# Startup schedule of the first layer: when the weight rows for the continuous fields are loaded and multiplied

A Trainium2 kernel in raw Bass, reviewed for correctness before it was run.

## The reference

~~~python
import numpy as np
import jax
import jax.numpy as jnp
def _softmax(x, axis=-1):
    return jax.nn.softmax(x, axis=axis)
def _gelu(x):
    return jax.nn.gelu(x, approximate=True)
def _silu(x):
    return jax.nn.silu(x)
def _sigmoid(x):
    return jax.nn.sigmoid(x)
def _layernorm(x, axis=-1, eps=1e-05):
    m = jnp.mean(x, axis=axis, keepdims=True)
    v = jnp.var(x, axis=axis, keepdims=True)
    return (x - m) / jnp.sqrt(v + eps)
def _scatter_add(tgt, idx, src, axis=0):
    return tgt.at[idx].add(src)
def _segment_sum(src, seg, n):
    return jax.ops.segment_sum(src, seg, n)
kernel_name = 'mk_rec_standalone_d1_rec_r8_0d7084'
def setup_inputs(seed: int=0):
    np.random.seed(seed)
    _w = jnp.asarray
    def _rec_inputs():
        import jax
        import jax.numpy as jnp
        _rk = jax.random.key(seed)
        r_conts = jax.random.uniform(jax.random.fold_in(_rk, 1), (2048, 13), jnp.float32, 0.0, 1)
        r_cates = jnp.stack([jax.random.randint(jax.random.fold_in(jax.random.fold_in(_rk, 2), 0), (2048,), 2, 12500, jnp.int32), jax.random.randint(jax.random.fold_in(jax.random.fold_in(_rk, 2), 1), (2048,), 1, 99999, jnp.int32), jax.random.randint(jax.random.fold_in(jax.random.fold_in(_rk, 2), 2), (2048,), 0, 12500, jnp.int32), jax.random.randint(jax.random.fold_in(jax.random.fold_in(_rk, 2), 3), (2048,), 5, 12500, jnp.int32), jax.random.randint(jax.random.fold_in(jax.random.fold_in(_rk, 2), 4), (2048,), 20, 99993, jnp.int32), jax.random.randint(jax.random.fold_in(jax.random.fold_in(_rk, 2), 5), (2048,), 0, 99993, jnp.int32), jax.random.randint(jax.random.fold_in(jax.random.fold_in(_rk, 2), 6), (2048,), 2, 99999, jnp.int32), jax.random.randint(jax.random.fold_in(jax.random.fold_in(_rk, 2), 7), (2048,), 2, 99995, jnp.int32), jax.random.randint(jax.random.fold_in(jax.random.fold_in(_rk, 2), 8), (2048,), 0, 99999, jnp.int32), jax.random.randint(jax.random.fold_in(jax.random.fold_in(_rk, 2), 9), (2048,), 2, 99986, jnp.int32), jax.random.randint(jax.random.fold_in(jax.random.fold_in(_rk, 2), 10), (2048,), 4, 99999, jnp.int32), jax.random.randint(jax.random.fold_in(jax.random.fold_in(_rk, 2), 11), (2048,), 15, 99999, jnp.int32), jax.random.randint(jax.random.fold_in(jax.random.fold_in(_rk, 2), 12), (2048,), 0, 99989, jnp.int32), jax.random.randint(jax.random.fold_in(jax.random.fold_in(_rk, 2), 13), (2048,), 5, 99990, jnp.int32), jax.random.randint(jax.random.fold_in(jax.random.fold_in(_rk, 2), 14), (2048,), 2, 99996, jnp.int32), jax.random.randint(jax.random.fold_in(jax.random.fold_in(_rk, 2), 15), (2048,), 3, 99994, jnp.int32), jax.random.randint(jax.random.fold_in(jax.random.fold_in(_rk, 2), 16), (2048,), 0, 99998, jnp.int32), jax.random.randint(jax.random.fold_in(jax.random.fold_in(_rk, 2), 17), (2048,), 13, 99998, jnp.int32), jax.random.randint(jax.random.fold_in(jax.random.fold_in(_rk, 2), 18), (2048,), 10, 12498, jnp.int32), jax.random.randint(jax.random.fold_in(jax.random.fold_in(_rk, 2), 19), (2048,), 0, 99999, jnp.int32), jax.random.randint(jax.random.fold_in(jax.random.fold_in(_rk, 2), 20), (2048,), 0, 99995, jnp.int32), jax.random.randint(jax.random.fold_in(jax.random.fold_in(_rk, 2), 21), (2048,), 1, 99998, jnp.int32), jax.random.randint(jax.random.fold_in(jax.random.fold_in(_rk, 2), 22), (2048,), 1, 99997, jnp.int32), jax.random.randint(jax.random.fold_in(jax.random.fold_in(_rk, 2), 23), (2048,), 2, 99989, jnp.int32), jax.random.randint(jax.random.fold_in(jax.random.fold_in(_rk, 2), 24), (2048,), 6, 12500, jnp.int32), jax.random.randint(jax.random.fold_in(jax.random.fold_in(_rk, 2), 25), (2048,), 2, 99995, jnp.int32)], axis=1)
        return (r_conts, r_cates)
    r_conts, r_cates = _rec_inputs()
    def _L0_rec_setup():
        import jax, jax.numpy as jnp
        import numpy as np
        CONT_FIELD = 13
        CATE_FIELD = 26
        VOCAB = 12500
        EMB_DIM = 64
        HIDDEN = [1024, 1024]
        B = 2048
        N_FIELDS = CONT_FIELD + CATE_FIELD
        COMB = N_FIELDS * (N_FIELDS - 1) // 2
        FIRST = EMB_DIM * N_FIELDS + COMB
        _ROWS, _COLS = np.triu_indices(N_FIELDS, k=1)
        ROWS = jnp.asarray(_ROWS)
        COLS = jnp.asarray(_COLS)
        def _layernorm(x, g, b, eps=1e-05):
            mu = jnp.mean(x, axis=-1, keepdims=True)
            var = jnp.mean((x - mu) ** 2, axis=-1, keepdims=True)
            return (x - mu) * jax.lax.rsqrt(var + eps) * g + b
        key = jax.random.key(seed)
        ks = jax.random.split(key, 12)
        a = np.square(3.0 / (CATE_FIELD * EMB_DIM))
        inp = {'conts': jax.random.uniform(ks[0], (B, CONT_FIELD), dtype=jnp.float32), 'cates': jax.random.randint(ks[1], (B, CATE_FIELD), 0, VOCAB), 'combs': jax.random.normal(ks[2], (B, COMB), dtype=jnp.float32), 'emb_table': jax.random.uniform(ks[3], (VOCAB, EMB_DIM), minval=-a, maxval=a, dtype=jnp.float32), 'W1': jax.random.normal(ks[4], (FIRST, HIDDEN[0]), dtype=jnp.float32) * (6.0 / (FIRST + HIDDEN[0])) ** 0.5, 'b1': jnp.zeros((HIDDEN[0],), jnp.float32), 'ln1_g': jnp.ones((HIDDEN[0],), jnp.float32), 'ln1_b': jnp.zeros((HIDDEN[0],), jnp.float32), 'W2': jax.random.normal(ks[5], (HIDDEN[0], HIDDEN[1]), dtype=jnp.float32) * (6.0 / (HIDDEN[0] + HIDDEN[1])) ** 0.5, 'b2': jnp.zeros((HIDDEN[1],), jnp.float32), 'ln2_g': jnp.ones((HIDDEN[1],), jnp.float32), 'ln2_b': jnp.zeros((HIDDEN[1],), jnp.float32), 'Wout': jax.random.normal(ks[6], (HIDDEN[1], 1), dtype=jnp.float32) * (6.0 / (HIDDEN[1] + 1)) ** 0.5, 'bout': jnp.zeros((1,), jnp.float32)}
        return inp
    _L0_rec_all = _L0_rec_setup()
    _L0_rec_in = {k: v for k, v in _L0_rec_all.items() if k in ('combs', 'emb_table', 'W1', 'b1', 'ln1_g', 'ln1_b', 'W2', 'b2', 'ln2_g', 'ln2_b', 'Wout', 'bout')}
    del _L0_rec_all
    return {'r_conts': r_conts, 'r_cates': r_cates, 'L0_rec_combs': _L0_rec_in['combs'], 'L0_rec_emb_table': _L0_rec_in['emb_table'], 'L0_rec_W1': _L0_rec_in['W1'], 'L0_rec_b1': _L0_rec_in['b1'], 'L0_rec_ln1_g': _L0_rec_in['ln1_g'], 'L0_rec_ln1_b': _L0_rec_in['ln1_b'], 'L0_rec_W2': _L0_rec_in['W2'], 'L0_rec_b2': _L0_rec_in['b2'], 'L0_rec_ln2_g': _L0_rec_in['ln2_g'], 'L0_rec_ln2_b': _L0_rec_in['ln2_b'], 'L0_rec_Wout': _L0_rec_in['Wout'], 'L0_rec_bout': _L0_rec_in['bout']}
def reference(r_conts, r_cates, L0_rec_combs, L0_rec_emb_table, L0_rec_W1, L0_rec_b1, L0_rec_ln1_g, L0_rec_ln1_b, L0_rec_W2, L0_rec_b2, L0_rec_ln2_g, L0_rec_ln2_b, L0_rec_Wout, L0_rec_bout):
    import jax
    import jax.numpy as jnp
    def _L0_rec_ref(conts, cates, combs, emb_table, W1, b1, ln1_g, ln1_b, W2, b2, ln2_g, ln2_b, Wout, bout):
        import jax, jax.numpy as jnp
        import numpy as np
        CONT_FIELD = 13
        CATE_FIELD = 26
        VOCAB = 12500
        EMB_DIM = 64
        HIDDEN = [1024, 1024]
        B = 2048
        N_FIELDS = CONT_FIELD + CATE_FIELD
        COMB = N_FIELDS * (N_FIELDS - 1) // 2
        FIRST = EMB_DIM * N_FIELDS + COMB
        _ROWS, _COLS = np.triu_indices(N_FIELDS, k=1)
        ROWS = jnp.asarray(_ROWS)
        COLS = jnp.asarray(_COLS)
        def _layernorm(x, g, b, eps=1e-05):
            mu = jnp.mean(x, axis=-1, keepdims=True)
            var = jnp.mean((x - mu) ** 2, axis=-1, keepdims=True)
            return (x - mu) * jax.lax.rsqrt(var + eps) * g + b
        cont_emb = emb_table[:CONT_FIELD][None, :, :] * conts[:, :, None]
        cate_emb = emb_table[cates]
        cc = jnp.concatenate([cont_emb, cate_emb], axis=1)
        gram = jnp.einsum('bfd,bgd->bfg', cc, cc)
        pairs = gram[:, ROWS, COLS]
        X = jnp.concatenate([cont_emb.reshape(cc.shape[0], -1), cate_emb.reshape(cc.shape[0], -1), pairs], axis=1)
        X = jax.nn.relu(_layernorm(X @ W1 + b1, ln1_g, ln1_b))
        X = jax.nn.relu(_layernorm(X @ W2 + b2, ln2_g, ln2_b))
        logit = jax.nn.sigmoid(X @ Wout + bout)
        return logit
    y = _L0_rec_ref(r_conts, r_cates, L0_rec_combs, L0_rec_emb_table, L0_rec_W1, L0_rec_b1, L0_rec_ln1_g, L0_rec_ln1_b, L0_rec_W2, L0_rec_b2, L0_rec_ln2_g, L0_rec_ln2_b, L0_rec_Wout, L0_rec_bout)
    return y
_drawn_inputs = setup_inputs
def setup_inputs(seed=0):
    import zlib
    import numpy as np
    out = dict(_drawn_inputs(seed))
    spreads = {'L0_rec_b1': (0.0, 0.1),
     'L0_rec_ln1_g': (1.0, 0.6),
     'L0_rec_ln1_b': (0.0, 2.0),
     'L0_rec_b2': (0.0, 0.589),
     'L0_rec_ln2_g': (1.0, 0.2),
     'L0_rec_ln2_b': (0.0, 0.35)}
    factors = {'r_conts': 64.0, 'L0_rec_emb_table': 64.0, 'L0_rec_W1': 64.0}
    for name, (base, spread) in spreads.items():
        noise = np.random.default_rng([zlib.crc32(name.encode()), seed]).standard_normal(out[name].shape)
        drawn = base * np.exp(spread * noise) if base else spread * noise
        out[name] = jnp.asarray(drawn.astype(out[name].dtype))
    for name, factor in factors.items():
        out[name] = (out[name] * factor).astype(out[name].dtype)
    return out
~~~

## The kernel before

This version passed the check below.

Parts that the change does not touch are left out, as marked.

~~~python
from contextlib import ExitStack
import numpy as np
import concourse.bass as bass
from concourse import mybir
F32 = mybir.dt.float32
F32R = mybir.dt.float32r
I32 = mybir.dt.int32
U32 = mybir.dt.uint32
ALU = mybir.AluOpType
ACT = mybir.ActivationFunctionType
P = 128
BATCH = 2048
TILES = BATCH // P
CONT = 13
CATE = 26
FIELDS = CONT + CATE
DIM = 64
VOCAB = 12500
HID = 1024
HALF = HID // 2
EPS = 1e-5
PAIR_ROW0 = FIELDS * DIM
EK = CATE * DIM // P
CC = CONT * CATE
NN = CONT * (CONT - 1) // 2
CONT_AT = CC + NN
FT = 3
PART = CONT_AT + CONT + 1 - FT * P
PART_PAD = 59
PACKED = FT * P + PART_PAD
V_AT = CONT_AT - FT * P
CATE_PAIRS = CATE * (CATE - 1) // 2
NF = 6
FK = 1
KT = EK + NF
K2 = HID // P
W2_AT = 4
W2_EARLY = 3
Y_PART = 2
Y_PARTS = K2 // Y_PART
GROUPS = ((0, 4), (4, 7), (7, 10), (10, 13))
NG = len(GROUPS)
SAMPLES = 4
QUAD = 32
E_ROWS = QUAD - CATE
E_LOW = CONT - E_ROWS
E_COLS = CONT + E_LOW
E_SLOTS = E_COLS // SAMPLES
MOVE = CATE + E_SLOTS
WIDE = MOVE * SAMPLES
STEPS = P // SAMPLES // 2
X_PARTS = ((0, 7), (7, 10), (10, 13))
XN = len(X_PARTS)
FILLS = 4
PER_FILL = STEPS // FILLS
V_TILES = (CONT + 1) // 2
V_FIRST = (V_TILES - 1, 0, 1, 2)
V_BEHIND = {3: 3, 6: 4, 9: 5}
V_LAST = 5
IN_FLIGHT = 4
STEADY = (0, "own 1", 1, 2, 3, "factor prev", 4, "own 2", "late prev", 13, 14, "own 3", 5, 15, 16, 17, 18, 6, 7,
          "gram 0", 8, "gram 1", 9, "gram 2", 10, "gram 3", 11, "next 0", 12)
FIRST = (0, 1, 2, 3, "own 1", 4, 5, 6, "v 4", "own 2", 7, 8, "v 5", "own 3", 9, 10, "gram 0", "gram 1", 11,
         "gram 2", "gram 3", "next 0", 12)
SECOND = (0, 1, 2, 3, "factor prev", "own 1", "late prev", 13, 4, 14, 5, 15, 6, "own 2", 16, 17, 18, 7, "own 3", 8, 9,
          "gram 0", 10, "gram 1", "gram 2", "gram 3", 11, "next 0", 12)
LAST = (0, "own 1", 1, 2, 3, "factor prev", 4, "own 2", "late prev", 13, 14, "own 3", 15, 16, 17, 18, 5, 6,
        "gram 0", 7, "gram 1", 8, "gram 2", "gram 3", 9, 10, 11, "factor", 12)
EMB_WAIT = {a: g + 1 for g, (a, b) in enumerate(GROUPS)}
def cont_at(i):
    return i * (FIELDS - 1) - i * (i - 1) // 2
def cate_at(f):
    return f * (CATE - 1) - f * (f - 1) // 2
def nn_at(i):
    return i * (CONT - 1) - i * (i - 1) // 2
def feature_tiles():
    cate0 = PAIR_ROW0 + CONT_AT
    return [(s, PAIR_ROW0 + P * s) for s in range(FT)] + [(FT + 1, cate0), (FT + 2, cate0 + P)]
def mixed_tile():
    left = CATE_PAIRS - 2 * P
    even, row = left // 16 * 16, PAIR_ROW0 + CONT_AT + 2 * P
    return [(0, CONT_AT - FT * P, PAIR_ROW0 + FT * P), (PART_PAD, even, row),
            (PART_PAD + even, left - even, row + even)]
def feature_rows():
    return np.zeros((P, FK), np.int32)
def build(nc, conts, cates, emb, W1, b1, g1, be1, W2, b2, g2, be2, Wout, bout, rows, out):
    h1_dram = nc.dram_tensor("h1_scratch", (P, TILES, HID), F32, kind="Internal").ap()
    with ExitStack() as memory:
        def sb(name, shape, dt=F32, ctx=memory):
            return ctx.enter_context(nc.sbuf_tensor(name, shape, dt))
        def sem(name):
            return memory.enter_context(nc.semaphore(name))
        raw = ExitStack()
        raw_hi = [sb(f"raw_hi{k}", [P, HID], F32, raw) for k in range(KT)]
        raw_lo = [sb(f"raw_lo{k}", [P, HID], F32, raw) for k in range(KT)]
        spare = sb("spare", [P, 2 * STEPS * P], F32, raw)
        cc_dots, cc_rows = [sb(name, [P, NF * P], F32, raw)[:, 0:E_COLS * QUAD].rearrange("p (e b) -> p e b", b=QUAD)
                            for name in ("cc_dots", "cc_rows")]
        raw.close()
        w1_hi = sb("w1_hi", [P, KT, HID], F32R)
        w1_lo = sb("w1_lo", [P, KT, HID], F32R)
        g_still = sb("g_still", [P, P, QUAD], F32R)
        f_slots = sb("f_slots", [P, 2, NF, P], F32R)
        g_move = sb("g_move", [P, MOVE, P], F32R)
        x_hl = sb("x_hl", [P, 2, EK, P], F32R)
        xb = sb("xb", [P, CATE * DIM])
        dots = sb("dots", [P, CATE, QUAD])
        chosen = dots[:, :, :].rearrange("p g b -> p (g b)")[:, 0:CATE_PAIRS]
        parts = dots[:, EK:CATE, :].rearrange("p g b -> p (g b)")
        vbd = parts[:, 0:V_TILES * CONT].rearrange("p (n i) -> p n i", i=CONT)
        e_cols = parts[:, 128:128 + E_COLS]
        e_low = parts[:, 160:160 + 4 * SAMPLES]
        feats = sb("feats", [P, PACKED])
        h1_row = sb("h1_row", [P, HID])
        pairs = h1_row[:, 0:CATE * QUAD].rearrange("p (g b) -> p g b", b=QUAD)
        conts_sb = sb("conts_sb", [P, TILES * CONT])
        c1 = sb("c1", [P, CONT])
        idx_all = sb("idx_all", [P, TILES * CATE], U32)
        idx = sb("idx", [P, 2, CATE], U32)
        rows_sb = sb("rows_sb", [P, FK], U32)
        ee_bc = sb("ee_bc", [P, NN])
        ident = sb("ident", [P, P])
        small = sb("small", [P, 4 * 4])
        bn = small[:, 0:12].rearrange("p (h s) -> p h s", h=2)
        mv = small[:, 12:14]
        bout_bc = small[:, 14:15]
        st = sb("st", [P, 8])
        logit = sb("logit", [P, TILES])
        prob = sb("prob", [P, TILES])
        g1_col = sb("g1_col", [P, K2])
        be1_col = sb("be1_col", [P, K2])
        spare_at = [0]
        def lent(n):
            spare_at[0] += n
            return spare[:, spare_at[0] - n:spare_at[0]]
        cates_sb = lent(TILES * CATE).bitcast(I32)
        cates_f = lent(TILES * CATE)
        shift = lent(TILES * CATE)
        eT = lent(CONT)
        ee = lent(NN)[0:DIM, :]
        ones = lent(P)[0:DIM, :]
        e13 = lent(2 * DIM)[0:CONT, :].rearrange("p (a d) -> p a d", a=2)
        y_hi = w1_hi[:, 0:2, :].rearrange("p a (k b) -> p a k b", k=K2)
        y_lo = w1_lo[:, 0:2, :].rearrange("p a (k b) -> p a k b", k=K2)
        h1 = raw_hi[2:4]
        y = raw_lo[2][:, :].rearrange("p (k b) -> p k b", k=K2)
        h2 = raw_lo[3][:, :]
        w2_hi, w2_lo = w1_hi[:, W2_AT:W2_AT + K2, :], w1_lo[:, W2_AT:W2_AT + K2, :]
        n2 = raw_lo[12:14]
        a2 = raw_lo[14:16]
        r2 = raw_lo[16][:, :]
        b2_bc, g2_bc, be2_bc, wout_bc = [raw_hi[k][:, :] for k in range(12, 16)]
        def pb(name):
            return memory.enter_context(nc.psum_tensor(name, [P, 2, HALF], F32))
        acc = [pb("acc0"), pb("acc1")]
        tr = pb("tr")
        gr = pb("gr")
        cates_in = sem("cates_in")
        conts_in = sem("conts_in")
        e13_in = sem("e13_in")
        rows_in = sem("rows_in")
        idx_step = sem("idx_step")
        idx_done = sem("idx_done")
        ident_ready = sem("ident_ready")
        w1_in = [sem(f"w1_in{k}") for k in range(KT)]
        w1_pad = sem("w1_pad")
        v_rows_in = [sem(f"v_rows_in{n}") for n in range(V_TILES)]
        b1_in = sem("b1_in")
        v_in = sem("v_in")
        w1_rounded = sem("w1_rounded")
        w1_split = sem("w1_split")
        v_done = sem("v_done")
        eT_ready = sem("eT_ready")
        setup = sem("setup")
        vbd_ready = sem("vbd_ready")
        s_ready = sem("s_ready")
        setup_done = sem("setup_done")
        gathered = [sem(f"gathered{g}") for g in range(NG)]
        trans_ready = sem("trans_ready")
        ts_hi = sem("ts_hi")
        ts_lo = sem("ts_lo")
        conts_done = sem("conts_done")
        cc_turned = sem("cc_turned")
        cc_whole = sem("cc_whole")
        feat_done = sem("feat_done")
        f_trans = sem("f_trans")
        f_hi = sem("f_hi")
        f_lo = sem("f_lo")
        gram_ready = sem("gram_ready")
        xg_hi = sem("xg_hi")
        xg_lo = sem("xg_lo")
        taken_act = sem("taken_act")
        taken_dve = sem("taken_dve")
        chosen_done = sem("chosen_done")
        pairs_done = sem("pairs_done")
        l_trans = sem("l_trans")
        late_hi = sem("late_hi")
        late_lo = sem("late_lo")
        tail_hi = sem("tail_hi")
        tail_lo = sem("tail_lo")
        acc_ready = sem("acc_ready")
        w1_free = sem("w1_free")
        ln = sem("ln")
        sqrt_done = sem("sqrt_done")
        norm_act = sem("norm_act")
        norm_dve = sem("norm_dve")
        h1_out = sem("h1_out")
        w2_in = [sem(f"w2_in{k}") for k in range(K2)]
        w2_hi_done = sem("w2_hi_done")
        w2_done = sem("w2_done")
        g1_in = sem("g1_in")
        par_in = sem("par_in")
        h1_in = [sem("h1_in0"), sem("h1_in1")]
        t2_ready = sem("t2_ready")
        y_ready = sem("y_ready")
        y_hi_done = sem("y_hi_done")
        y_split = sem("y_split")
        acc2_ready = sem("acc2_ready")
        first_half = sem("first_half")
        half_sum = sem("half_sum")
        h2_done = sem("h2_done")
        n2_ready = sem("n2_ready")
        a2_mul = sem("a2_mul")
        a2_ready = sem("a2_ready")
        logit_done = sem("logit_done")
        prob_done = sem("prob_done")
        out_done = sem("out_done")
        passed = sem("passed")
        LN_STEPS = 8
        def at(x):
            return slice(x, x + 1) if isinstance(x, int) else bass.ds(x, 1)
        block = memory.enter_context(nc.Block())
        def stands_alone(eng):
            eng.sem_inc(passed, 1)
        def t_bank(g):
            return (tr[:, 0, :], gr[:, 1, :])[g % 2]
        def gram_part(q, s):
            banks = (gr, tr)[q % 2][QUAD * s:QUAD * (s + 1), :, 0:PER_FILL * WIDE]
            return banks.rearrange("p u (c g s) -> p s u c g", c=PER_FILL, s=SAMPLES)[:, s, :, :, 0:CATE]
        def cc_part(q, half):
            at = slice(half * P // 2, (half + 1) * P // 2)
            banks = (gr, tr)[q % 2][at, :, 0:PER_FILL * WIDE].rearrange("p u (c w) -> p u c w", c=PER_FILL)
            to = cc_dots[at, :, :].rearrange("p e (u j) -> p u j e", u=2)
            return to[:, :, PER_FILL * q:PER_FILL * (q + 1), :], banks[:, :, :, SAMPLES * CATE:WIDE]
        def dots_part(q, s):
            to = dots[QUAD * s:QUAD * (s + 1), :, :].rearrange("p g (u j) -> p u j g", u=2)
            return to[:, :, PER_FILL * q:PER_FILL * (q + 1), :]
        def still_to(h, a, b, of):
            return g_still[DIM * h:DIM * (h + 1), :, of + 2 * a:2 * b:2].rearrange("p (j s) f -> p s j f", s=SAMPLES)
        def still_from(a, b, of):
            return x_hl[DIM * of:DIM * (of + 1), 0, a:b, :].rearrange("p k (s j) -> p s j k", s=SAMPLES)
        def still_psum(g, of):
            a, b = GROUPS[g]
            bank = t_bank(g)[DIM * of:DIM * (of + 1), 0:(b - a) * P]
            return bank.rearrange("p (k s j) -> p s j k", k=b - a, s=SAMPLES)
        def move_part(n, of, to):
            a, b = X_PARTS[n]
            return (g_move[DIM * to:DIM * (to + 1), of + 2 * a:2 * b:2, :],
                    x_hl[DIM * of:DIM * (of + 1), 0, a:b, :])
        def late_view(h):
            return f_slots[:, h, FT:NF, :].rearrange("p k b -> p (k b)")
        def late_psum():
            return gr[:, 0, 0:3 * P]
        def factor_view(h):
            return f_slots[:, h, 0:FT, :].rearrange("p k b -> p (k b)")
        def factor_psum():
            return tr[:, 1, 0:FT * P]
        def tail_view(h):
            return f_slots[0:PART_PAD, h, FT, :]
        def tail_psum():
            return gr[0:PART_PAD, 0, 3 * P:4 * P]
        def sums2(par):
            return acc[par]
        def load_h1(eng, x, par):
            if not isinstance(x, int) or x >= 2:
                eng.wait_ge(t2_ready, x - 1)
                stands_alone(eng)
            eng.dma_start(h1[par][:, :], h1_dram[:, at(x), :].rearrange("p o n -> p (o n)")).then_inc(h1_in[par], 16)
        def v_rows(n):
            m = min(P, CONT * DIM - n * P)
            return raw_hi[EK + n][0:m, :] if n < NF else h1_row[0:m, :]
        @block.sync
        def _(sp):
            sp.dma_start(e13[:, 0, :], emb[0:CONT, :]).then_inc(e13_in, 16)
            sp.dma_start(e13[:, 1, :], emb[0:CONT, :]).then_inc(e13_in, 16)
            loads = [(v_rows(n), n * P, v_rows_in[n]) for n in V_FIRST]
            for k in range(EK):
                loads.append((raw_lo[k][:, :], (CONT + 2 * k) * DIM, w1_in[k]))
                if k in V_BEHIND:
                    n = V_BEHIND[k]
                    loads.append((v_rows(n), n * P, v_rows_in[n]))
            sp.dma_start(raw_lo[EK + FT][PART - 1:PART, :], b1.unsqueeze(0)).then_inc(b1_in, 16)
            for s, row in feature_tiles():
                loads.append((raw_lo[EK + s][:, :], row, w1_in[EK + s]))
            for n, (to, row, landed) in enumerate(loads):
                if n >= IN_FLIGHT:
                    sp.wait_ge(loads[n - IN_FLIGHT][2], 16)
                sp.dma_start(to, W1[row:row + to.shape[0], :]).then_inc(landed, 16)
            for at_row, n, row in mixed_tile():
                sp.dma_start(raw_lo[EK + FT][at_row:at_row + n, :], W1[row:row + n, :]).then_inc(w1_in[EK + FT], 16)
            sp.wait_ge(acc_ready, 2)
            with nc.allow_non_contiguous_dma(reason="a parameter to each partition"):
                sp.dma_start(g1_col[:, :], g1.rearrange("(n p) -> p n", p=P)).then_inc(g1_in, 16)
                sp.dma_start(be1_col[:, :], be1.rearrange("(n p) -> p n", p=P)).then_inc(g1_in, 16)
            sp.dma_start(bout_bc[:, :], bout.unsqueeze(0).to_broadcast([P, 1])).then_inc(g1_in, 16)
            sp.wait_ge(w1_free, 4)
            sp.wait_ge(h1_out, 16 * 2)
            load_h1(sp, 0, 0)
            load_h1(sp, 1, 1)
            for k in range(K2):
                sp.wait_ge(w1_free, W2_AT + k + 1)
                sp.dma_start(raw_lo[W2_AT + k][:, :], W2[k * P:k * P + P, :]).then_inc(w2_in[k], 16)
            sp.wait_ge(w1_free, 16)
            sp.dma_start(b2_bc, b2.unsqueeze(0).to_broadcast([P, HID])).then_inc(par_in, 16)
            sp.dma_start(g2_bc, g2.unsqueeze(0).to_broadcast([P, HID])).then_inc(par_in, 16)
            sp.dma_start(be2_bc, be2.unsqueeze(0).to_broadcast([P, HID])).then_inc(par_in, 16)
            sp.dma_start(wout_bc, Wout.rearrange("n o -> o n").to_broadcast([P, HID])).then_inc(par_in, 16)
            sp.wait_ge(h1_out, 16 * (TILES - 1))
            with sp.Fori(0, (TILES - 4) // 2) as i:
                for u in range(2):
                    load_h1(sp, 2 * i + (2 + u), u)
            load_h1(sp, TILES - 2, 0)
            sp.wait_ge(h1_out, 16 * TILES)
            load_h1(sp, TILES - 1, 1)
            sp.wait_ge(prob_done, 1)
            sp.dma_start(out.rearrange("(p x) o -> p (x o)", x=TILES), prob[:, :]).then_inc(out_done, 16)
            sp.wait_ge(out_done, 16)
        @block.gpsimd
        def _(pool):
            nc.gpsimd.memset(ident[:, :], 0.0).then_inc(ident_ready, 1)
            pool.wait_ge(ident_ready, 1)
            nc.gpsimd.affine_select(out=ident[:, :], in_=ident[:, :], compare_op=ALU.not_equal, fill=1.0,
                                    base=0, pattern=[[-1, P]], channel_multiplier=1).then_inc(ident_ready, 1)
            def rows_under_zeros():
                nc.gpsimd.indirect_dma_start(
                    out=raw_lo[EK + FT][PART:PART_PAD, :], out_offset=None, in_=W1,
                    in_offset=bass.IndirectOffsetOnAxis(ap=rows_sb[0:PART_PAD - PART, 0:1], axis=0),
                ).then_inc(w1_pad, 16)
            def progress(x, f):
                if f == 7:
                    pool.wait_ge(f_trans, x - 1)
                    stands_alone(pool)
                elif f == 10:
                    pool.wait_ge(l_trans, x - 1)
                    stands_alone(pool)
                elif f == 14:
                    pool.wait_ge(trans_ready, NG * x)
                    stands_alone(pool)
                elif f in (21, 23, 25):
                    pool.wait_ge(gram_ready, FILLS * (x - 1) + (f - 19) // 2)
                    stands_alone(pool)
            def gather(x, par, first=False, tied=False):
                pool.wait_ge(idx_done, x + 1)
                stands_alone(pool)
                for g, (a, b) in enumerate(GROUPS):
                    if not first:
                        pool.wait_ge(trans_ready, NG * (x - 1) + g + 1)
                        stands_alone(pool)
                    for f in range(2 * a, 2 * b):
                        if tied:
                            progress(x, f)
                        nc.gpsimd.indirect_dma_start(
                            out=xb[:, f * DIM:(f + 1) * DIM], out_offset=None, in_=emb,
                            in_offset=bass.IndirectOffsetOnAxis(
                                ap=idx[:, par, f:f + 1], axis=0),
                        ).then_inc(gathered[g], 16)
            gather(0, 0, first=True)
            gather(1, 1)
            pool.wait_ge(rows_in, 16)
            rows_under_zeros()
            with pool.Fori(0, (TILES - 2) // 2) as i:
                for u in range(2):
                    gather(2 * i + (2 + u), u, tied=True)
            def affine2(x, par):
                pool.wait_ge(n2_ready, x + 1)
                if not isinstance(x, int) or x >= 2:
                    pool.wait_ge(logit_done, x - 1)
                nc.gpsimd.tensor_tensor(a2[par][:, :], n2[par][:, :], g2_bc, ALU.mult).then_inc(a2_mul, 1)
                pool.wait_ge(a2_mul, x + 1)
                nc.gpsimd.tensor_tensor(a2[par][:, :], a2[par][:, :], be2_bc, ALU.add).then_inc(a2_ready, 1)
            pool.wait_ge(par_in, 16 * 4)
            for x in range(2):
                affine2(x, x)
            with pool.Fori(0, (TILES - 4) // 2) as i:
                for u in range(2):
                    affine2(2 * i + (2 + u), u)
        @block.tensor
        def _(pe):
            def three(o, a, b, w, v, first, last):
                nc.tensor.matmul(o, a, w, start=first, stop=False)
                nc.tensor.matmul(o, a, v, start=False, stop=False)
                return nc.tensor.matmul(o, b, w, start=False, stop=last)
            def stationary(h, kt):
                return x_hl[:, h, kt, :] if kt < EK else f_slots[:, h, kt - EK, :]
            def half_k_tile(par, kt, h):
                return three(acc[par][:, h, :], stationary(0, kt), stationary(1, kt),
                             w1_hi[:, kt, h * HALF:(h + 1) * HALF],
                             w1_lo[:, kt, h * HALF:(h + 1) * HALF], kt == 0, kt == KT - 1)
            def transpose_group(x, g, first=False):
                a, b = GROUPS[g]
                n = 16 * 2 * (b - a)
                pe.wait_ge(gathered[g], n * x + n)
                if g >= 2:
                    pe.wait_ge(xg_lo, NG * x + g - 1)
                elif not first:
                    all_taken(x - 1)
                for kt in range(a, b):
                    last = nc.tensor.transpose(t_bank(g)[:, (kt - a) * P:(kt - a + 1) * P],
                                               xb[:, kt * P:(kt + 1) * P], ident[:, :])
                last.then_inc(trans_ready, 1)
            def all_taken(x):
                pe.wait_ge(taken_act, FILLS * x + FILLS)
                pe.wait_ge(taken_dve, FILLS * x + FILLS)
            def factor(x):
                pe.wait_ge(feat_done, x + 1)
                all_taken(x)
                for t in range(FT):
                    last = nc.tensor.transpose(tr[:, 1, t * P:(t + 1) * P], feats[:, t * P:(t + 1) * P], ident[:, :])
                last.then_inc(f_trans, 1)
            def late(x):
                pe.wait_ge(chosen_done, x + 1)
                for n, a in enumerate((CATE_PAIRS - P, 0, P)):
                    nc.tensor.transpose(gr[:, 0, n * P:(n + 1) * P], chosen[:, a:a + P], ident[:, :])
                nc.tensor.transpose(gr[0:PART_PAD, 0, 3 * P:4 * P], feats[:, FT * P:PACKED],
                                    ident[:, :]).then_inc(l_trans, 1)
            def gram(x, q, first=False):
                if q >= 2:
                    pe.wait_ge(taken_act, FILLS * x + q - 1)
                    pe.wait_ge(taken_dve, FILLS * x + q - 1)
                elif q == 1:
                    if not first:
                        pe.wait_ge(f_lo, x)
                else:
                    pe.wait_ge(xg_hi, XN * x + XN)
                    pe.wait_ge(xg_lo, NG * x + NG)
                    if not first:
                        pe.wait_ge(tail_lo, x)
                for c in range(PER_FILL):
                    for u in range(2):
                        j = STEPS * u + PER_FILL * q + c
                        to = (gr, tr)[q % 2][:, u, c * WIDE:(c + 1) * WIDE]
                        last = nc.tensor.matmul(to, g_still[:, SAMPLES * j:SAMPLES * (j + 1), :].rearrange("p s f -> p (s f)"),
                                                g_move[:, :, j:P:P // SAMPLES], start=True, stop=True)
                last.then_inc(gram_ready, 1)
            pe.wait_ge(ident_ready, 2)
            pe.wait_ge(e13_in, 32)
            nc.tensor.transpose(tr[:, 0, 0:CONT], e13[:, :, :].rearrange("p a d -> p (a d)"),
                                ident[0:CONT, 0:CONT]).then_inc(eT_ready, 1)
            pe.wait_ge(vbd_ready, 1)
            nc.tensor.matmul(tr[:, 1, 0:NN], ones, ee, start=True, stop=True).then_inc(s_ready, 1)
            def v_product(n):
                pe.wait_ge(v_rows_in[n], 16)
                rows_n = v_rows(n)
                for h in range(2):
                    done = nc.tensor.matmul(acc[1][0:CONT, h, :], vbd[0:rows_n.shape[0], n, :],
                                            rows_n[:, h * HALF:(h + 1) * HALF],
                                            start=n == V_FIRST[0], stop=n == V_LAST)
                if n == V_LAST:
                    done.then_inc(v_done, 1)
            for n in V_FIRST:
                v_product(n)
            v_product(3)
            pe.wait_ge(setup_done, 1)
            transpose_group(0, 0, first=True)
            def share(x, what, first, last):
                if what == "own 1":
                    transpose_group(x, 1, first)
                elif what == "own 2":
                    transpose_group(x, 2)
                elif what == "own 3":
                    transpose_group(x, 3)
                elif what in ("v 4", "v 5"):
                    v_product(int(what[-1]))
                elif what in ("gram 0", "gram 1", "gram 2", "gram 3"):
                    gram(x, int(what[-1]), first)
                elif what == "factor":
                    factor(x)
                elif what == "next 0" and not last:
                    transpose_group(x + 1, 0)
                elif what == "factor prev":
                    factor(x - 1)
                elif what == "late prev":
                    late(x - 1)
            def k_tile(x, par, kt):
                if kt in EMB_WAIT:
                    pe.wait_ge(ts_lo, NG * x + EMB_WAIT[kt])
                if kt == EK:
                    pe.wait_ge(f_lo, x + 1)
                if kt == EK + FT:
                    pe.wait_ge(tail_lo, x + 1)
                for h in range(2):
                    done = half_k_tile(par, kt, h)
                if kt == KT - 1:
                    done.then_inc(acc_ready, 1)
                return done
            def iteration(x, par, order=STEADY, first=False, last=False):
                if not isinstance(x, int) or x >= 2:
                    pe.wait_ge(norm_act, x - 1)
                    pe.wait_ge(norm_dve, x - 1)
                elif x == 1:
                    pe.wait_ge(v_in, 1)
                for what in order:
                    if isinstance(what, str):
                        share(x, what, first, last)
                    elif what < EK:
                        if first:
                            pe.wait_ge(w1_split, what + 1)
                        done = k_tile(x, par, what)
                        if last:
                            done.then_inc(w1_free, 1)
                    else:
                        if isinstance(x, int) and x == 1:
                            pe.wait_ge(w1_split, what + 1)
                        k_tile(x - 1, 1 - par, what)
                if last:
                    for kt in range(EK, KT):
                        if kt == EK + 2:
                            late(x)
                            transpose2(0, 0)
                        done = k_tile(x, par, kt)
                        if kt < KT - 1:
                            done.then_inc(w1_free, 1)
                    product2(0, 0, first=True)
            def transpose2(x, par):
                t = tr if par == 0 else gr
                if isinstance(x, int) and x < 2:
                    pe.wait_ge(*((f_lo, TILES), (tail_lo, TILES))[par])
                pe.wait_ge(h1_in[par], 8 * x + 16 - 8 * par)
                if not isinstance(x, int) or x >= 2:
                    pe.wait_ge(y_ready, K2 * (x - 1))
                for k in range(K2):
                    last = nc.tensor.transpose(t[:, k // 4, (k % 4) * P:(k % 4 + 1) * P],
                                               h1[par][:, k * P:(k + 1) * P], ident[:, :])
                last.then_inc(t2_ready, 1)
            def product2(x, par, first=False, last=False):
                if isinstance(x, int) and x < 2:
                    pe.wait_ge(norm_act, TILES - 1 + x)
                    pe.wait_ge(norm_dve, TILES - 1 + x)
                else:
                    pe.wait_ge(h2_done, x - 1)
                if last:
                    for h in range(2):
                        for k in range(K2):
                            if h == 0 and k % Y_PART == 0:
                                pe.wait_ge(y_split, Y_PARTS * x + k // Y_PART + 1)
                            done = three(sums2(par)[:, h, :], y_hi[:, par, k, :], y_lo[:, par, k, :],
                                         w2_hi[:, k, h * HALF:(h + 1) * HALF],
                                         w2_lo[:, k, h * HALF:(h + 1) * HALF], k == 0, k == K2 - 1)
                        if h == 0:
                            done.then_inc(first_half, 1)
                    done.then_inc(acc2_ready, 1)
                    return
                for k in range(K2):
                    if k % Y_PART == 0:
                        pe.wait_ge(y_split, Y_PARTS * x + k // Y_PART + 1)
                    if first:
                        pe.wait_ge(w2_done, k + 1)
                    for h in range(2):
                        done = three(sums2(par)[:, h, :], y_hi[:, par, k, :], y_lo[:, par, k, :],
                                     w2_hi[:, k, h * HALF:(h + 1) * HALF],
                                     w2_lo[:, k, h * HALF:(h + 1) * HALF], k == 0, k == K2 - 1)
                    if k == 0:
                        transpose2(x + 1, 1 - par)
                done.then_inc(acc2_ready, 1)
            iteration(0, 0, FIRST, first=True)
            iteration(1, 1, SECOND)
            iteration(2, 0)
            with pe.Fori(0, (TILES - 4) // 2) as i:
                for u in range(2):
                    iteration(2 * i + (3 + u), 1 - u)
            iteration(TILES - 1, 1, LAST, last=True)
            product2(1, 1)
            product2(2, 0)
            product2(3, 1)
            with pe.Fori(0, (TILES - 6) // 2) as i:
                for u in range(2):
                    product2(2 * i + (4 + u), u)
            product2(TILES - 2, 0)
            product2(TILES - 1, 1, last=True)
        @block.scalar
        def _(act):
            def h1_store(x):
                act.wait_ge(norm_act, x + 1)
                act.wait_ge(norm_dve, x + 1)
                stands_alone(act)
                act.dma_start(h1_dram[:, at(x), :].rearrange("p o n -> p (o n)"), h1_row[:, :]).then_inc(h1_out, 16)
            act.dma_start(cates_sb, cates.rearrange("(p x) f -> p (x f)", x=TILES)).then_inc(cates_in, 16)
            act.dma_start(rows_sb[:, :], rows.bitcast(U32)).then_inc(rows_in, 16)
            act.dma_start(conts_sb[:, :], conts.rearrange("(p x) f -> p (x f)", x=TILES)).then_inc(conts_in, 16)
            def split_group(x, g):
                a, b = GROUPS[g]
                n = (b - a) * P
                act.wait_ge(trans_ready, NG * x + g + 1)
                nc.scalar.copy(x_hl[:, 0, a:b, :].rearrange("p k b -> p (k b)"), t_bank(g)[:, 0:n]).then_inc(ts_hi, 1)
            def still_copies(x, n):
                act.wait_ge(ts_hi, NG * x + n + 2)
                for of in range(2):
# ... lines 598 to 661 left out
            def iteration(x, par, first=False, last=False):
                second = isinstance(x, int) and x == 1
                if first:
# ... lines 665 to 669 left out
                    split_group(0, 3)
                elif second:
                    w1_hi_part(16)
                    split_group(1, 2)
# ... lines 674 to 686 left out
                if first:
# ... lines 688 to 696 left out
                    move_copies(1, 0)
                elif last:
                    factor_hi(x)
                    act.wait_ge(w1_free, W2_AT)
# ... lines 701 to 769 left out
        def _(dve):
            TT = nc.vector.tensor_tensor
            TS = nc.vector.tensor_scalar
            STT = nc.vector.scalar_tensor_tensor
# ... lines 774 to 905 left out
            def cate_pairs(x):
                dve.wait_ge(pairs_done, x + 1)
                S = pairs[:, :, :]
# ... lines 909 to 963 left out
            def iteration(x, par, first=False, last=False):
                second = isinstance(x, int) and x == 1
                if first:
# ... lines 967 to 969 left out
                    split_group(0, 3)
                elif second:
                    w1_lo_part(16)
                    split_group(1, 2)
# ... lines 974 to 985 left out
                if first:
# ... lines 987 to 1000 left out
                    cont_features(1)
                elif last:
                    turn_dots(x)
                    cate_features(x)
# ... lines 1005 to 1102 left out
_INS = ["r_conts", "r_cates", "L0_rec_emb_table", "L0_rec_W1", "L0_rec_b1", "L0_rec_ln1_g", "L0_rec_ln1_b",
        "L0_rec_W2", "L0_rec_b2", "L0_rec_ln2_g", "L0_rec_ln2_b", "L0_rec_Wout", "L0_rec_bout"]
def kernel(**inputs):
# ... lines 1106 to 1109 left out
    for name in _INS:
        a = np.ascontiguousarray(inputs[name])
        arrays[f"in_{name}"] = a
        args.append(nc.dram_tensor(f"in_{name}", a.shape, mybir.dt.from_np(a.dtype), kind="ExternalInput").ap())
    arrays["feature_rows"] = feature_rows()
    args.append(nc.dram_tensor("feature_rows", (P, FK), I32, kind="ExternalInput").ap())
    args.append(nc.dram_tensor("out", (BATCH, 1), F32, kind="ExternalOutput").ap())
# ... lines 1117 to 1120 left out
~~~

## The change

The continuous fields' part of W1 is folded at startup into a 13-row matrix V, built by seven block-diagonal products that accumulate in `acc[1]`. The change lets all thirteen categorical W1 tiles load ahead of the last three V row blocks, so the first batch tile's matmuls get their weights sooner. The products for blocks 3, 4 and 5 move later in the tensor queue, in among and after the first tile's gram fills, where their rows should have landed. V is still finished before the second batch tile needs `acc[1]`.

~~~diff
--- before.py
+++ after.py
@@ -54,15 +54,15 @@
 FILLS = 4
 PER_FILL = STEPS // FILLS
 V_TILES = (CONT + 1) // 2
 V_FIRST = (V_TILES - 1, 0, 1, 2)
-V_BEHIND = {3: 3, 6: 4, 9: 5}
+V_BEHIND_K, V_BEHIND = 2 * (CATE // 4), (3, 4, 5)
 V_LAST = 5
 IN_FLIGHT = 4
 STEADY = (0, "own 1", 1, 2, 3, "factor prev", 4, "own 2", "late prev", 13, 14, "own 3", 5, 15, 16, 17, 18, 6, 7,
           "gram 0", 8, "gram 1", 9, "gram 2", 10, "gram 3", 11, "next 0", 12)
-FIRST = (0, 1, 2, 3, "own 1", 4, 5, 6, "v 4", "own 2", 7, 8, "v 5", "own 3", 9, 10, "gram 0", "gram 1", 11,
-         "gram 2", "gram 3", "next 0", 12)
+FIRST = (0, 1, 2, 3, "own 1", 4, 5, 6, "own 2", 7, 8, "own 3", 9, 10, "gram 0", "gram 1", "v 3",
+         "gram 2", "gram 3", "v 4", "v 5", 11, "next 0", 12)
 SECOND = (0, 1, 2, 3, "factor prev", "own 1", "late prev", 13, 4, 14, 5, 15, 6, "own 2", 16, 17, 18, 7, "own 3", 8, 9,
           "gram 0", 10, "gram 1", "gram 2", "gram 3", 11, "next 0", 12)
 LAST = (0, "own 1", 1, 2, 3, "factor prev", 4, "own 2", "late prev", 13, 14, "own 3", 15, 16, 17, 18, 5, 6,
         "gram 0", 7, "gram 1", 8, "gram 2", "gram 3", 9, 10, 11, "factor", 12)
@@ -285,11 +285,10 @@
             sp.dma_start(e13[:, 1, :], emb[0:CONT, :]).then_inc(e13_in, 16)
             loads = [(v_rows(n), n * P, v_rows_in[n]) for n in V_FIRST]
             for k in range(EK):
                 loads.append((raw_lo[k][:, :], (CONT + 2 * k) * DIM, w1_in[k]))
-                if k in V_BEHIND:
-                    n = V_BEHIND[k]
-                    loads.append((v_rows(n), n * P, v_rows_in[n]))
+                if k == V_BEHIND_K:
+                    loads += [(v_rows(n), n * P, v_rows_in[n]) for n in V_BEHIND]
             sp.dma_start(raw_lo[EK + FT][PART - 1:PART, :], b1.unsqueeze(0)).then_inc(b1_in, 16)
             for s, row in feature_tiles():
                 loads.append((raw_lo[EK + s][:, :], row, w1_in[EK + s]))
             for n, (to, row, landed) in enumerate(loads):
@@ -458,9 +457,8 @@
                 if n == V_LAST:
                     done.then_inc(v_done, 1)
             for n in V_FIRST:
                 v_product(n)
-            v_product(3)
             pe.wait_ge(setup_done, 1)
             transpose_group(0, 0, first=True)
             def share(x, what, first, last):
                 if what == "own 1":
@@ -468,9 +466,9 @@
                 elif what == "own 2":
                     transpose_group(x, 2)
                 elif what == "own 3":
                     transpose_group(x, 3)
-                elif what in ("v 4", "v 5"):
+                elif what in ("v 3", "v 4", "v 5"):
                     v_product(int(what[-1]))
                 elif what in ("gram 0", "gram 1", "gram 2", "gram 3"):
                     gram(x, int(what[-1]), first)
                 elif what == "factor":
~~~

## The check

The check is the build for the chip, then a run in the instruction-level simulator with its race detector on. The run must end, and the outputs must be finite and agree with the reference within bounds. The ways it can end:

A. it passes
B. a data race: two accesses to the same memory (SBUF, PSUM or DRAM) that nothing orders, a PSUM bank conflict among them
C. a semaphore race: a wait that different increments can meet, or an increment or clear that is not ordered with a wait and can change what the wait sees
D. deadlock or hang: instructions wait on each other for ever, whether the build finds the cycle, the simulator stops, or the run times out
E. NaN or inf turns up in an output or on the way
F. wrong values: finite, but they differ from the reference by more than the check allows
G. a read of memory that was never written or still holds another tile's data, or an access out of bounds
H. the build refuses the kernel: no space, an operand or instruction that the hardware rules do not allow, or a check of the builder such as low-precision accumulation
I. the chip stops the program with an error

## The review, before the run

**Load list.** `V_BEHIND_K` is 2 * (26 // 4) = 12, the last `k` in `range(EK)` because EK = 13. All three late blocks are therefore queued once. The list holds 4 + 13 + 3 + 5 = 25 loads. Each waits only for the load four places earlier and never for an engine, so the sync queue cannot stall on the tensor queue. Each `v_rows_in[n]` still receives 16 once. Safe.

**Row buffers.** Blocks 3 to 5 land in `raw_hi[16..18]`, which alias `w1_hi[16..18]`. The splits of those tiles have to come after `v_done`, which is still raised by block 5, the last product. Block 6 in `h1_row` stays in `V_FIRST`. Safe as far as the visible code shows.

**PSUM.** The V group starts at block 6 and stops at block 5 in both banks of `acc[1]`, partitions 0 to 12. Tile 0 accumulates in `acc[0]`; transposes and grams use `tr` and `gr`. No other start flag reaches `acc[1]` before `pe.wait_ge(v_in, 1)`. Safe.

**The stationary operand `vbd`.** It has no memory of its own. `parts = dots[:, EK:CATE, :]` and `vbd = parts[:, 0:V_TILES * CONT]`, so it covers 91 floats at the start of `dots` row g = 13. `dots` is where the gram fills are evacuated: `dots_part(q, s)` spans all 26 values of g, and columns 4q..4q+3 and 16+4q..16+4q+3.

In `parts` offsets:
- Fill 0 writes 0–3, 16–19, 32–35, 48–51, 64–67 and 80–83 within `vbd`.
- Block 3 reads 39–51, so 48–51 collide with fill 0.
- Block 4 reads 52–64. Fill 0 hits 64, fill 1 hits 52–55, fill 2 hits 56–59 and fill 3 hits 60–63.
- Block 5 reads 65–77. Fill 0 hits 65–67, and later fills hit the rest.

The four `s` slices cover all 128 partitions, so every partition is affected.

**What ordered this before.** "v 5" preceded "gram 0" in the tensor queue. The `gram_ready` increment that releases the evacuation therefore came after the last read of `vbd`.

Now the order is "gram 0", "gram 1", "v 3", "gram 2", "gram 3", "v 4", "v 5". Once gram 0 raises `gram_ready`, ScalarE and VectorE may write `dots`. `v_product(3)` waits only for `v_rows_in[3]`, so nothing orders its read against the fill 0 writes. The Trainium skill's architecture page says engines run in parallel and are ordered only through semaphores.

The evacuation of fill 0 cannot be held back until after "v 3". "gram 2" waits for `taken_act` and `taken_dve` to reach 1, and "v 3" raises no semaphore. "v 4" and "v 5" likewise race the evacuations of fills 2 and 3.

**Values.** "gram 3" waits for two fills to be taken, so fills 0 and 1 are certainly in `dots` before "v 4" reads. Even with a benign race, V for continuous fields 8 to 11 would be built from gram dots instead of embeddings. The output would be wrong in every batch row. The race should be reported before that comparison.

**Deadlock.** The unseen ScalarE and VectorE code waits for `v_done` somewhere. If that wait preceded `split_group(0, 3)` or the evacuation of fill 0 or fill 1 in iteration 0, "gram 0", "gram 2" or "gram 3" would never be released, and "v 5" sits behind them. The copy of V and the splits from tile 13 on most likely follow the evacuations. The original order also made a separate `v_done` wait before evacuation unnecessary. This remains the main alternative.

**Tile 11 and 12.** Their `w1_split` waits now follow "v 5" and nothing ahead of them needs those tiles. Safe.

**Least trust:** the lifetime of `vbd` inside `dots`, against "v 3", "v 4" and "v 5" in `FIRST`.

A 3%, B 81%, C 1%, D 9%, E 1%, F 4%, G 1%, H 0%, I 0%

Forecast: B

## The result

The version failed with a data race.

~~~text
RaceCondition: Single-core race (core 0)
WRITE(dots) without proper synchronization with prior op READ(dots) which is PE instruction #107, but this WRITE is only synchronized with PE instructions through #97.
Prior Instruction I-767 :  PE Matmult out=[dt.float32@acc1_set+512:[[1024, 13], [1, 512]]] in=[dt.float32@raw_hi16_set+512:[[1024, 128], [1, 512]], dt.float32@dots_set+455:[[832, 128], [1, 13]]] start_tensor_calc=False stop_tensor_calc=False tile_size=(128, 32) tile_position=(0, 0) 
Current Instruction I-3301 : DVE TensorScalarPtr wait:S[gram_ready]>=1 out=[dt.float32@dots_set+53248:[[832, 32], [16, 2], [1, 4], [32, 26]]] in=[dt.float32@gr_set+65538:[[1024, 32], [512, 2], [124, 4], [4, 26]], 0.5] op0=AluOpType.mult reverse0=False op1=AluOpType.bypass reverse1=False apply_transpose=False is_tensor_scalar_addr=False is_scalar_tensor_tensor=False is_tensor_tensor_scan=False negate_second_output=False 
~~~

## The repair

A later version passed the same check. Against the failing version:

~~~diff
--- before.py
+++ after.py
@@ -88,32 +88,32 @@
     with ExitStack() as memory:
         def sb(name, shape, dt=F32, ctx=memory):
             return ctx.enter_context(nc.sbuf_tensor(name, shape, dt))
         def sem(name):
             return memory.enter_context(nc.semaphore(name))
         raw = ExitStack()
         raw_hi = [sb(f"raw_hi{k}", [P, HID], F32, raw) for k in range(KT)]
         raw_lo = [sb(f"raw_lo{k}", [P, HID], F32, raw) for k in range(KT)]
         spare = sb("spare", [P, 2 * STEPS * P], F32, raw)
-        cc_dots, cc_rows = [sb(name, [P, NF * P], F32, raw)[:, 0:E_COLS * QUAD].rearrange("p (e b) -> p e b", b=QUAD)
-                            for name in ("cc_dots", "cc_rows")]
+        cc_wide = [sb(name, [P, NF * P], F32, raw) for name in ("cc_dots", "cc_rows")]
+        cc_dots, cc_rows = [t[:, 0:E_COLS * QUAD].rearrange("p (e b) -> p e b", b=QUAD) for t in cc_wide]
+        vbd = cc_wide[0][:, E_COLS * QUAD:E_COLS * QUAD + V_TILES * CONT].rearrange("p (n i) -> p n i", i=CONT)
         raw.close()
         w1_hi = sb("w1_hi", [P, KT, HID], F32R)
         w1_lo = sb("w1_lo", [P, KT, HID], F32R)
         g_still = sb("g_still", [P, P, QUAD], F32R)
         f_slots = sb("f_slots", [P, 2, NF, P], F32R)
         g_move = sb("g_move", [P, MOVE, P], F32R)
         x_hl = sb("x_hl", [P, 2, EK, P], F32R)
         xb = sb("xb", [P, CATE * DIM])
         dots = sb("dots", [P, CATE, QUAD])
         chosen = dots[:, :, :].rearrange("p g b -> p (g b)")[:, 0:CATE_PAIRS]
         parts = dots[:, EK:CATE, :].rearrange("p g b -> p (g b)")
-        vbd = parts[:, 0:V_TILES * CONT].rearrange("p (n i) -> p n i", i=CONT)
         e_cols = parts[:, 128:128 + E_COLS]
         e_low = parts[:, 160:160 + 4 * SAMPLES]
         feats = sb("feats", [P, PACKED])
         h1_row = sb("h1_row", [P, HID])
         pairs = h1_row[:, 0:CATE * QUAD].rearrange("p (g b) -> p g b", b=QUAD)
         conts_sb = sb("conts_sb", [P, TILES * CONT])
         c1 = sb("c1", [P, CONT])
         idx_all = sb("idx_all", [P, TILES * CATE], U32)
         idx = sb("idx", [P, 2, CATE], U32)
~~~

## Which parts matter

Each of these was run through the same check:

- only the part of the repair at lines 97 to 98 (from `cc_dots, cc_rows = [sb(name, [P, NF * P], F32, raw)[:, 0:E_COLS * QUAD`) of the failing version: failed with a data race, as before

## Why

**Where the two accesses meet.** `vbd` has no memory of its own in the failing version. The lines `parts = dots[:, EK:CATE, :]` and `vbd = parts[:, 0:V_TILES * CONT]` place it in `dots`, from column 13 * 32 = 416 on. The gram evacuations write `dots`: `dots_part(q, s)` covers all 26 values of g.

The message's read at `dots_set+455` starts at 455 - 416 = 39 = 3 * 13. It reads `raw_hi16` and writes `acc1_set+512`, so it is the second half of `v_product(3)`, reading columns 455 to 467. The message's write starts at 53248 / 832 = partition 64. It is fill 0 of slice s = 2, columns 32g + 0..3 and 32g + 16..19. At g = 14 the latter are 464 to 467, so real bytes overlap.

**The order of events.** Counting only transposes and matmuls in the tensor queue:
- Setup is 1 transpose and 1 matmul, `V_FIRST` is 8 and `transpose_group(0, 0)` is 4, making 14.
- Tiles 0 to 10 are 6 each, 66 in all, and "own 1" to "own 3" are 3 each, making 89.
- "gram 0" is 8 and ends at #97, where it increments `gram_ready`.
- "gram 1" is 8 and ends at #105, and "v 3" is #106 and #107.

These are the message's two numbers. VectorE's write waits for `gram_ready` >= 1, so it follows #97. Nothing makes it follow #107.

Before the change, block 3 was multiplied before the `setup_done` wait, and "v 4" and "v 5" stood ahead of "gram 0". Every read of `vbd` came before the increment that released the first gram evacuation into `dots`. Reordering `FIRST` removed that guarantee without giving `vbd` another home.

The message names only "v 3". By the same offsets, "v 4" (columns 52 to 64 of `parts`) and "v 5" (65 to 77) also overlap the fills.

**The repair.** The new line puts `vbd` in `cc_wide[0]`, at columns 640 to 730 of a tile of 768 (`E_COLS * QUAD` = 640, `V_TILES * CONT` = 91). The view `cc_dots` ends at column 639, so the fills no longer touch it.

Those bytes alias `f_slots[:, 0, 5, :]`, which `late_view(0)` covers. Tile 0's late transposes stand in iteration 1 ("late prev"), behind every V product in the tensor queue. The copy into `f_slots` lies in left-out lines, but the whole repair passed with the race detector on. This cures the fault: the conflicting bytes are separate, and the late V products stay where the change put them.

**Which lines count.** With lines 97 to 98 alone the run failed as before. The old line `vbd = parts[:, 0:V_TILES * CONT]...` still stood further down and rebound the name to `dots`. So deleting that line is needed. Deleting it alone would leave `vbd` undefined (not run). Splitting the tile into `cc_wide` only gives access to its unused tail; the two `cc_` views keep their shapes. The new load order is kept in the passing version and is not the fault.

**Not settled.** No run shows the output the failing version would have given.

## On a chip

It would do harm on a chip. The Trainium skill's architecture page calls unsynchronised concurrent access to the same memory a real hazard, and nothing in the code shown orders "v 3" against the writes of fills 0 and 1. "v 4" is worse: "gram 3", ahead of it in the queue, waits for two fills to be taken, so if those counts mark finished writes (the increments are left out), "v 4" and "v 5" always read gram dots in `vbd` and the continuous rows of the first-layer weights come out finite and wrong; this rests on the code, not on a chip run.

## The review in hindsight

The forecast was right, and it named the pair that the tool later printed. The deciding step was "It has no memory of its own", followed by the offsets: "Block 3 reads 39–51, so 48–51 collide with fill 0." Those are columns 464 to 467 of `dots` in the message. The review then checked what releases the write and found that "v 3" waits only for its rows.

Two details were inexact. Fill 1 also writes offset 39, so block 3 meets it as well.

The sentence "V for continuous fields 8 to 11 would be built from gram dots instead of embeddings" took the fields from the block number. The row of V is given by the column within the 13, since each product writes `acc[1][0:CONT, h, :]`. The writes of fills 0 and 1, the two that "gram 3" waits for, hit columns 0 to 3 and 12 of block 4 and columns 0 to 6 of block 5. So blocks 4 and 5 spoil V rows 0 to 6 and 12 first; rows 7 to 11 depend on the later fills or, for 9 to 11, on whether fill 0 lands before "v 3" reads. By the code, the conclusion of wrong values in every row stands; no run shows it.

## What to carry to other kernels

When work is moved later in an engine's queue, list every operand it reads and look up where each one is allocated, small constants included. A view carved out of a buffer that the steady state writes needs its last read ordered before the first such write that touches the view's own bytes; here that held because the read stood before the increment that releases the write. When moving a view to other memory, remove the old definition too: a later line that binds the same name undoes the move.
